# Transpose-back and layer-norm statistics phase: source of the statistics and the semaphores around the PSUM tile

A Trainium2 kernel in raw Bass, reviewed for correctness before it was run.

## The reference

~~~python
import numpy as np
import jax
import jax.numpy as jnp
def _softmax(x, axis=-1):
    return jax.nn.softmax(x, axis=axis)
def _gelu(x):
    return jax.nn.gelu(x, approximate=True)
def _silu(x):
    return jax.nn.silu(x)
def _sigmoid(x):
    return jax.nn.sigmoid(x)
def _layernorm(x, axis=-1, eps=1e-05):
    m = jnp.mean(x, axis=axis, keepdims=True)
    v = jnp.var(x, axis=axis, keepdims=True)
    return (x - m) / jnp.sqrt(v + eps)
def _scatter_add(tgt, idx, src, axis=0):
    return tgt.at[idx].add(src)
def _segment_sum(src, seg, n):
    return jax.ops.segment_sum(src, seg, n)
kernel_name = 'mk_gnn_resnorm_d2_gnn_r8_6657ee'
def setup_inputs(seed: int=0):
    np.random.seed(seed)
    _w = jnp.asarray
    def _rec_inputs():
        import jax
        import jax.numpy as jnp
        _gk = jax.random.key(seed)
        x = -0.000202 + 1 * jax.random.normal(jax.random.fold_in(_gk, 1), (6250, 128), jnp.float32)
        _s = jax.random.randint(jax.random.fold_in(_gk, 2), (100000,), 0, 6250, jnp.int32)
        _d = jax.random.randint(jax.random.fold_in(_gk, 3), (100000,), 0, 6250, jnp.int32)
        _loop = jnp.arange(6250, dtype=jnp.int32)
        src = jnp.concatenate([_s, _d, _loop])
        dst = jnp.concatenate([_d, _s, _loop])
        _o = jnp.argsort(dst, stable=True)
        src = src[_o]
        dst = dst[_o]
        edge_type_9 = jax.random.randint(jax.random.fold_in(_gk, 13), (206250,), 0, 9, jnp.int32)
        return (x, src, dst, edge_type_9)
    x, src, dst, edge_type_9 = _rec_inputs()
    def _L0_gnn_setup():
        import jax, jax.numpy as jnp
        import numpy as np
        NUM_EDGE_TYPES = 8
        HIDDEN = 128
        N_NODES = 6250
        N_EDGES = 75000
        def _gru_cell(x, h, W_ih, W_hh, b_ih, b_hh):
            H = h.shape[-1]
            gi = x @ W_ih.T + b_ih
            gh = h @ W_hh.T + b_hh
            i_r, i_z, i_n = (gi[:, :H], gi[:, H:2 * H], gi[:, 2 * H:])
            h_r, h_z, h_n = (gh[:, :H], gh[:, H:2 * H], gh[:, 2 * H:])
            r = jax.nn.sigmoid(i_r + h_r)
            z = jax.nn.sigmoid(i_z + h_z)
            n = jnp.tanh(i_n + r * h_n)
            return (1.0 - z) * n + z * h
        key = jax.random.key(seed)
        ks = jax.random.split(key, 10)
        H = HIDDEN
        h = jax.random.normal(ks[0], (N_NODES, H), dtype=jnp.float32)
        edge_index = jax.random.randint(ks[1], (2, N_EDGES), 0, N_NODES, dtype=jnp.int32)
        edge_type = jax.random.randint(ks[2], (N_EDGES,), 0, NUM_EDGE_TYPES + 1, dtype=jnp.int32)
        s = 1.0 / np.sqrt(H)
        W_msg = jax.random.uniform(ks[3], (H, H), jnp.float32, -s, s)
        b_msg = jax.random.uniform(ks[4], (H,), jnp.float32, -s, s)
        edge_embed = jax.random.normal(ks[5], (NUM_EDGE_TYPES + 1, H), dtype=jnp.float32)
        W_ih = jax.random.uniform(ks[6], (3 * H, H), jnp.float32, -s, s)
        W_hh = jax.random.uniform(ks[7], (3 * H, H), jnp.float32, -s, s)
        b_ih = jax.random.uniform(ks[8], (3 * H,), jnp.float32, -s, s)
        b_hh = jax.random.uniform(ks[9], (3 * H,), jnp.float32, -s, s)
        return {'h': h, 'edge_index': edge_index, 'edge_type': edge_type, 'num_nodes': N_NODES, 'W_msg': W_msg, 'b_msg': b_msg, 'edge_embed': edge_embed, 'W_ih': W_ih, 'W_hh': W_hh, 'b_ih': b_ih, 'b_hh': b_hh}
    _L0_gnn_all = _L0_gnn_setup()
    _L0_gnn_in = {k: v for k, v in _L0_gnn_all.items() if k in ('W_msg', 'b_msg', 'edge_embed', 'W_ih', 'W_hh', 'b_ih', 'b_hh')}
    del _L0_gnn_all
    def _L1_gnn_setup():
        import jax, jax.numpy as jnp
        import numpy as np
        NEG_SLOPE = 0.2
        key = jax.random.key(seed)
        k1, k2, k3, k4, k5 = jax.random.split(key, 5)
        N, D, E = (1250, 128, 80000)
        feat = jax.random.normal(k1, (N, D), dtype=jnp.float32)
        fc_weight = jax.random.normal(k2, (D, D), dtype=jnp.float32) / jnp.sqrt(jnp.float32(D))
        attn = jax.random.normal(k3, (1, 1, D), dtype=jnp.float32) * 0.1
        eps = jnp.zeros((1,), dtype=jnp.float32)
        src = jax.random.randint(k4, (E,), 0, N, dtype=jnp.int32)
        dst = jax.random.randint(k5, (E,), 0, N, dtype=jnp.int32)
        return {'feat': feat, 'fc_weight': fc_weight, 'attn': attn, 'eps': eps, 'src': src, 'dst': dst}
    _L1_gnn_all = _L1_gnn_setup()
    _L1_gnn_in = {k: v for k, v in _L1_gnn_all.items() if k in ('fc_weight', 'attn', 'eps')}
    del _L1_gnn_all
    return {'x': x, 'src': src, 'dst': dst, 'edge_type_9': edge_type_9, 'L0_gnn_W_msg': _L0_gnn_in['W_msg'], 'L0_gnn_b_msg': _L0_gnn_in['b_msg'], 'L0_gnn_edge_embed': _L0_gnn_in['edge_embed'], 'L0_gnn_W_ih': _L0_gnn_in['W_ih'], 'L0_gnn_W_hh': _L0_gnn_in['W_hh'], 'L0_gnn_b_ih': _L0_gnn_in['b_ih'], 'L0_gnn_b_hh': _L0_gnn_in['b_hh'], 'L1_gnn_fc_weight': _L1_gnn_in['fc_weight'], 'L1_gnn_attn': _L1_gnn_in['attn'], 'L1_gnn_eps': _L1_gnn_in['eps']}
def reference(x, src, dst, edge_type_9, L0_gnn_W_msg, L0_gnn_b_msg, L0_gnn_edge_embed, L0_gnn_W_ih, L0_gnn_W_hh, L0_gnn_b_ih, L0_gnn_b_hh, L1_gnn_fc_weight, L1_gnn_attn, L1_gnn_eps):
    import jax
    import jax.numpy as jnp
    def _L0_gnn_ref(h, edge_index, edge_type, num_nodes, W_msg, b_msg, edge_embed, W_ih, W_hh, b_ih, b_hh):
        import jax, jax.numpy as jnp
        import numpy as np
        NUM_EDGE_TYPES = 8
        HIDDEN = 128
        N_NODES = 6250
        N_EDGES = 75000
        def _gru_cell(x, h, W_ih, W_hh, b_ih, b_hh):
            H = h.shape[-1]
            gi = x @ W_ih.T + b_ih
            gh = h @ W_hh.T + b_hh
            i_r, i_z, i_n = (gi[:, :H], gi[:, H:2 * H], gi[:, 2 * H:])
            h_r, h_z, h_n = (gh[:, :H], gh[:, H:2 * H], gh[:, 2 * H:])
            r = jax.nn.sigmoid(i_r + h_r)
            z = jax.nn.sigmoid(i_z + h_z)
            n = jnp.tanh(i_n + r * h_n)
            return (1.0 - z) * n + z * h
        src = edge_index[0]
        dst = edge_index[1]
        src_h = h[src] @ W_msg.T + b_msg
        emb = edge_embed[jnp.clip(edge_type, 0, NUM_EDGE_TYPES)]
        msg = src_h + emb
        messages = jax.ops.segment_sum(msg, dst, num_segments=num_nodes)
        h_new = _gru_cell(messages, h[:num_nodes], W_ih, W_hh, b_ih, b_hh)
        result = jnp.zeros_like(h).at[:num_nodes].set(h_new)
        return result
    def _L1_gnn_ref(feat, fc_weight, attn, eps, src, dst):
        import jax, jax.numpy as jnp
        import numpy as np
        NEG_SLOPE = 0.2
        N = feat.shape[0]
        proj = feat @ fc_weight.T
        el = proj[src]
        er = proj[dst]
        a = attn.reshape(-1)
        e = jnp.sum(jax.nn.leaky_relu(el + er, NEG_SLOPE) * a, axis=-1)
        gate = jax.nn.sigmoid(jnp.sum(el * er, axis=-1))
        w = jax.nn.sigmoid(e * gate)
        msg = feat[src] * w[:, None]
        neigh_sum = jax.ops.segment_sum(msg, dst, num_segments=N)
        deg = jax.ops.segment_sum(jnp.ones_like(w), dst, num_segments=N)
        neigh = neigh_sum / jnp.maximum(deg, 1.0)[:, None]
        rst = (1.0 + eps[0]) * feat + neigh
        return rst
    edge_index = jnp.stack([src, dst])
    x = _layernorm(x + _L0_gnn_ref(x, edge_index, edge_type_9, 6250, L0_gnn_W_msg, L0_gnn_b_msg, L0_gnn_edge_embed, L0_gnn_W_ih, L0_gnn_W_hh, L0_gnn_b_ih, L0_gnn_b_hh), axis=-1)
    x = _layernorm(x + _L1_gnn_ref(x, L1_gnn_fc_weight, L1_gnn_attn, L1_gnn_eps, src, dst), axis=-1)
    return x
_drawn_inputs = setup_inputs
def setup_inputs(seed=0):
    import zlib
    import numpy as np
    out = dict(_drawn_inputs(seed))
    spreads = {}
    factors = {'L0_gnn_b_ih': 8.0, 'L0_gnn_b_hh': 8.0, 'L1_gnn_fc_weight': 2.898, 'L1_gnn_attn': 3.083}
    for name, (base, spread) in spreads.items():
        noise = np.random.default_rng([zlib.crc32(name.encode()), seed]).standard_normal(out[name].shape)
        drawn = base * np.exp(spread * noise) if base else spread * noise
        out[name] = jnp.asarray(drawn.astype(out[name].dtype))
    for name, factor in factors.items():
        out[name] = (out[name] * factor).astype(out[name].dtype)
    return out
~~~

## The kernel before

This version failed with a data race:

~~~text
PsumBankConflict: PSUM bank conflict (core 0): DVE READ(y_ps) and the earlier Activation READ(y_ps) both use PSUM bank 0, partitions 0-31, and nothing orders them: the earlier instruction is Activation instruction #83 and engine DVE is only synchronized with Activation instructions through #82. Two engines may not access one 2048-byte PSUM bank within the same 32-partition quadrant at the same time, reads included and whether or not their bytes overlap (here partitions 0-111 on Activation and 0-111 on DVE): the bank is one single-ported RAM per partition and the hardware does not arbitrate. On trn2 the NEFF runs to completion and NRT reports TRAINIUM_NC_ERROR_TYPE_PSUM_COLLISION (NRT_EXEC_COMPLETED_WITH_ERR, code 1004), a colliding read can return corrupted data and a colliding Activation or DVE write is mostly dropped; measured for every pairing of a PE write, an Activation read or write and a DVE read or write in one block, clean across quadrants and across banks. Order the two with a semaphore wait, or put them on different banks. (neuron-cc's scheduler fences such pairs, in a pass concourse does not run; Tile serializes the accesses to each PSUM bank.)
Prior Instruction I-1018 : ACT TensorCopy out=[dt.float32@nodes_set:R[Activation_tmp_1025][[7168, 112], [1, 512]]] in=[dt.float32@y_ps_set:[[512, 112], [1, 512]]]  update:S[y_copied]++1
[cut]
~~~

Parts that the change does not touch are left out, as marked.

~~~python
from contextlib import ExitStack, contextmanager
import concourse.bass as bass
from concourse import mybir
F32 = mybir.dt.float32
BF16 = mybir.dt.bfloat16
I32 = mybir.dt.int32
ALU = mybir.AluOpType
ACT = mybir.ActivationFunctionType
AX = mybir.AxisListType
RMAX = bass.bass_isa.ReduceOp.max
P = 128
CHUNK = 7
NC = 4
GROUP = CHUNK * NC
NODES = 112
QUAD = 4
LN_EPS = 1e-5
LEAK = 0.2
FAR = 1.0e6
def graph_layers(nc, x, src, dst, edge_type, W_msg, b_msg, edge_embed, W_ih, W_hh, b_ih, b_hh,
                 fc_weight, attn, eps, out):
    N, D = x.shape
    E = src.shape[0]
    NT = edge_embed.shape[0]
    assert D == P and W_ih.shape == (3 * D, D)
    NG = -(-E // (P * GROUP))
    TILES = NG * GROUP
    QN = QUAD * NODES
    NQ = 2 * (-(-N // (2 * QN)))
    NTL = NQ * QUAD
    NPAD = max(NTL * NODES, N + P)
    MAXB = NG * (-(-N // P))
    WIDE = max(NPAD, NTL * D)
    rows = nc.dram_tensor("rows", [NPAD, 2 * D], F32).ap()
    parts = nc.dram_tensor("parts", [NPAD, 3 * D], BF16).ap()
    with ExitStack() as whole:
        def sb(name, shape, dt, ctx=whole):
            return ctx.enter_context(nc.sbuf_tensor(name, shape, dt))
        def psum(name, shape, dt, ctx):
            return ctx.enter_context(nc.psum_tensor(name, shape, dt))
        def sem(name):
            return whole.enter_context(nc.semaphore(name))
        nodes = sb("nodes", [NODES, NTL, D], F32)
        work = sb("work", [P, WIDE], F32)
        sums = sb("sums", [P, NPAD], F32)
# ... lines 46 to 63 left out
        rdeg = sb("rdeg", [NODES, NTL], F32)
        stats = sb("stats", [NODES, QUAD, 6], F32)
        moments = sb("moments", [NODES, NTL, 2], F32)
        rstd = sb("rstd", [NODES, NTL], F32)
# ... lines 68 to 77 left out
        with ExitStack() as ph:
# ... lines 79 to 111 left out
            with nc.Block() as block:
                @block.sync
                def _(sp):
# ... lines 115 to 129 left out
                    if ft:
                        sp.dma_start(nodes[:, 0:ft, :], x[0:ft * NODES, :].rearrange("(t p) f -> p t f", p=NODES)
                                     ).then_inc(nodes_in, 16)
                    if fr:
                        sp.dma_start(nodes[0:fr, ft, :], x[ft * NODES:N, :]).then_inc(nodes_in, 16)
                    sp.wait_ge(zeros_done, 2)
                    for r in range(NTL * NODES, NPAD, P):
# ... lines 137 to 179 left out
                def _(dve):
# ... lines 181 to 183 left out
                    dve.memset(type_i[:, last], 0).then_inc(pads_done, 1)
                    dve.memset(nodes[:, ft:NTL, :], 0.0).then_inc(pads_done, 1)
                    dve.memset(work[:, 0:2 * D], 0.0).then_inc(zeros_done, 1)
                    dve.memset(sums[:], 0.0).then_inc(zeros_done, 1)
# ... lines 188 to 212 left out
                    dve.tensor_scalar(ext[:, 0:NG], ext[:, 0:NG], -1.0, None, ALU.mult).then_inc(ext_done, 1)
                    dve.wait_ge(ext_reduced, 1)
                    dve.tensor_scalar(first_f[:], ext_all[:, 0:NG], -1.0, None, ALU.mult)
                    dve.tensor_scalar(first_i[:], ext_all[:, 0:NG], -1.0, None, ALU.mult)
                    dve.tensor_tensor(span_f[:], ext_all[:, NG:2 * NG], ext_all[:, 0:NG], ALU.add).then_inc(prep, 1)
                    dve.wait_ge(prep, 4)
                    dve.tensor_copy(span_i[:], span_f[:]).then_inc(prep, 1)
                    dve.wait_ge(prep, 5)
                    dve.tensor_single_scalar(win_i[:], span_i[:], 7, ALU.arith_shift_right).then_inc(prep, 1)
                    dve.wait_ge(prep, 6)
                    dve.tensor_scalar(nwin_i[:], win_i[:], 1.0, None, ALU.add)
        with ExitStack() as ph:
            got = sb("got0", [P, NC, CHUNK, D], F32, ph)
            hot = sb("hot0", [P, NC, CHUNK, P], F32, ph)
            kind = sb("kind", [P, NC, CHUNK, NT], F32, ph)
            xt_ps = psum("xt_ps", [P, 512], F32, ph)
            sum_ps = psum("sum_ps", [P, 512], F32, ph)
            cnt_ps = psum("cnt_ps", [P, 512], F32, ph)
            idx_in = [sem(f"idx_in0_{c}") for c in range(NC)]
            gathered = [sem(f"gathered0_{c}") for c in range(NC)]
            hot_done = sem("hot_done0")
            summed = sem("summed0")
            added = sem("added0")
            dl_done = sem("dl_done0")
            xt_done = sem("xt_done")
            xt_copied = sem("xt_copied")
            with nc.Block() as block:
                @block.sync
                def _(sp):
                    with every_body(sp, sp.alloc_register("k_sp0")) as (g, j, k):
                        for c in range(NC):
                            sp.wait_ge(summed, NC * k + c + 1)
                            sp.dma_start(idx[:, c, :], src_tab[:, bass.ds(g * GROUP + c * CHUNK, CHUNK)]
                                         ).then_inc(idx_in[c], 16)
                @block.gpsimd
                def _(pool):
                    with every_body(pool, pool.alloc_register("k_pool0")) as (g, j, k):
                        for c in range(NC):
                            pool.wait_ge(idx_in[c], 16 * k + 16)
                            for i in range(CHUNK):
                                pool.indirect_dma_start(
                                    got[:, c, i, :], None, x,
                                    bass.IndirectOffsetOnAxis(ap=idx[:, c, i:i + 1], axis=0)
                                ).then_inc(gathered[c], 16)
                @block.vector
                def _(dve):
                    count = dve.alloc_register("k_dve0")
                    dve.reg_mov(count, 0)
                    dve.sem_inc(added, 2)
                    where = dve.alloc_register("where_dve0")
                    with dve.Fori(0, NG) as g:
                        nw = dve.value_load(nwin_i[0:1, bass.ds(g, 1)], min_val=1, max_val=-(-N // P))
                        base = dve.value_load(first_i[0:1, bass.ds(g, 1)], min_val=0, max_val=N - 1)
                        dve.reg_mov(where, base)
                        k0 = dve.snap(count, min_val=0, max_val=MAXB)
                        dve.tensor_scalar(dl[:], dst_f[:, bass.ds(g * GROUP, GROUP)],
                                          first_f[:, bass.ds(g, 1)], None, ALU.subtract).then_inc(dl_done, 1)
                        dve.wait_ge(dl_done, k0 + g + 1)
                        with dve.Fori(0, nw) as j:
                            k = dve.snap(count, min_val=0, max_val=MAXB)
                            for c in range(NC):
                                dve.wait_ge(summed, NC * k + c + 1)
                                dve.tensor_tensor(
                                    kind[:, c, :, :],
                                    type_f[:, bass.ds(g * GROUP + c * CHUNK, CHUNK)].unsqueeze(2)
                                    .to_broadcast([P, CHUNK, NT]),
                                    iota_f[:, 0:NT].unsqueeze(1).to_broadcast([P, CHUNK, NT]), ALU.is_equal)
                                dve.tensor_tensor(
                                    hot[:, c, :, :],
                                    iota_f[:].unsqueeze(1).to_broadcast([P, CHUNK, P]),
                                    dl[:, c * CHUNK:(c + 1) * CHUNK].unsqueeze(2).to_broadcast([P, CHUNK, P]),
                                    ALU.is_equal).then_inc(hot_done, 1)
                            dve.wait_ge(hot_done, NC * k + NC)
                            dve.tensor_scalar(dl[:], dl[:], float(P), None, ALU.subtract).then_inc(dl_done, 1)
                            dve.wait_ge(dl_done, k + g + 2)
                            dve.wait_ge(summed, NC * k + 2 * NC)
                            dve.wait_ge(added, 2 * k + 2)
                            at = dve.snap(where, min_val=0, max_val=N - 1)
                            dve.tensor_tensor(sums[:, bass.ds(at, P)], sums[:, bass.ds(at, P)],
                                              sum_ps[:, 0:P], ALU.add).then_inc(added, 1)
                            dve.tensor_tensor(counts[:, bass.ds(at, P)], counts[:, bass.ds(at, P)],
                                              cnt_ps[0:NT, 0:P], ALU.add).then_inc(added, 1)
                            dve.reg_add(where, where, P)
                            dve.reg_add(count, count, 1)
                @block.scalar
                def _(act):
                    act.sem_inc(xt_copied, 1)
                    with act.Fori(0, NQ) as q:
                        act.wait_ge(xt_done, q + 1)
                        act.copy(work[:, bass.ds(q * QN, QN)], xt_ps[:, 0:QN]).then_inc(xt_copied, 1)
                @block.tensor
                def _(pe):
                    for q in range(NQ):
                        pe.wait_ge(xt_copied, q + 1)
                        for i in range(QUAD):
                            t = pe.transpose(xt_ps[:, i * NODES:(i + 1) * NODES],
                                             nodes[:, q * QUAD + i, :],
                                             ident[0:NODES, 0:NODES])
                        t.then_inc(xt_done, 1)
                    pe.sem_inc(summed, NC)
                    with every_body(pe, pe.alloc_register("k_pe0")) as (g, j, k):
                        pe.wait_ge(added, 2 * k + 2)
                        for c in range(NC):
                            pe.wait_ge(gathered[c], 16 * CHUNK * k + 16 * CHUNK)
                            pe.wait_ge(hot_done, NC * k + c + 1)
                            for i in range(CHUNK):
                                n = c * CHUNK + i
                                pe.matmul(cnt_ps[0:NT, 0:P], kind[:, c, i, :], hot[:, c, i, :],
                                          start=(n == 0), stop=(n == GROUP - 1))
                                mm = pe.matmul(sum_ps[:, 0:P], got[:, c, i, :], hot[:, c, i, :],
                                               start=(n == 0), stop=(n == GROUP - 1))
                            mm.then_inc(summed, 1)
        with ExitStack() as ph:
            msg = sb("msg", [P, QN], F32, ph)
            r_s = sb("r_s", [P, QN], F32, ph)
            z_s = sb("z_s", [P, QN], F32, ph)
            n_s = sb("n_s", [P, QN], F32, ph)
            t_s = sb("t_s", [P, QN], F32, ph)
            d_s = sb("d_s", [P, QN], F32, ph)
            msg_ps = psum("msg_ps", [P, 512], F32, ph)
            r_ps = psum("r_ps", [P, 512], F32, ph)
            z_ps = psum("z_ps", [P, 512], F32, ph)
            i_ps = psum("i_ps", [P, 512], F32, ph)
            h_ps = psum("h_ps", [P, 512], F32, ph)
            msg_done = sem("msg_done")
            msg_copied = sem("msg_copied")
            gates = sem("gates")
            r_done = sem("r_done")
            z_done = sem("z_done")
            pre_done = sem("pre_done")
            n_done = sem("n_done")
            y_done = sem("y_done")
            with nc.Block() as block:
                @block.tensor
                def _(pe):
                    pe.sem_inc(gates, 3)
                    with pe.Fori(0, NQ) as q:
                        cols = bass.ds(q * QN, QN)
                        pe.wait_ge(msg_copied, q + 1)
                        pe.matmul(msg_ps[:, 0:QN], wT[:, 0, :], sums[:, cols], start=True, stop=False)
                        pe.matmul(msg_ps[:, 0:QN], table[:], counts[:, cols], start=False, stop=True
                                  ).then_inc(msg_done, 1)
                        pe.wait_ge(z_done, q + 1)
                        pe.wait_ge(pre_done, 2 * q + 2)
                        pe.matmul(r_ps[:, 0:QN], wT[:, 5, :], work[:, cols], start=True, stop=False)
                        pe.matmul(z_ps[:, 0:QN], wT[:, 6, :], work[:, cols], start=True, stop=False)
                        pe.matmul(h_ps[:, 0:QN], wT[:, 7, :], work[:, cols], start=True, stop=True)
                        pe.wait_ge(msg_copied, q + 2)
                        pe.matmul(r_ps[:, 0:QN], wT[:, 2, :], msg[:], start=False, stop=True).then_inc(gates, 1)
                        pe.matmul(i_ps[:, 0:QN], wT[:, 4, :], msg[:], start=True, stop=True).then_inc(gates, 1)
                        pe.matmul(z_ps[:, 0:QN], wT[:, 3, :], msg[:], start=False, stop=True).then_inc(gates, 1)
                @block.scalar
                def _(act):
                    act.sem_inc(msg_copied, 1)
                    act.sem_inc(z_done, 1)
                    with act.Fori(0, NQ) as q:
                        act.wait_ge(msg_done, q + 1)
                        act.wait_ge(gates, 3 * q + 3)
                        act.copy(msg[:], msg_ps[:, 0:QN]).then_inc(msg_copied, 1)
                        act.wait_ge(gates, 3 * q + 4)
                        act.activation(r_s[:], r_ps[:, 0:QN], ACT.Sigmoid, bias=brz[:, 0:1]).then_inc(r_done, 1)
                        act.wait_ge(gates, 3 * q + 6)
                        act.wait_ge(y_done, 4 * q + 4)
                        act.activation(z_s[:], z_ps[:, 0:QN], ACT.Sigmoid, bias=brz[:, 1:2]).then_inc(z_done, 1)
                        act.wait_ge(pre_done, 2 * q + 4)
                        act.activation(n_s[:], t_s[:], ACT.Tanh, bias=bih[:, 2:3]).then_inc(n_done, 1)
                @block.vector
                def _(dve):
                    dve.sem_inc(pre_done, 2)
                    dve.sem_inc(y_done, 4)
                    with dve.Fori(0, NQ) as q:
                        cols = bass.ds(q * QN, QN)
                        dve.wait_ge(r_done, q + 1)
                        dve.wait_ge(gates, 3 * q + 5)
                        dve.scalar_tensor_tensor(out=t_s[:], in0=h_ps[:, 0:QN], scalar=bhh[:, 2:3], in1=r_s[:],
                                                 op0=ALU.add, op1=ALU.mult).then_inc(pre_done, 1)
                        dve.wait_ge(pre_done, 2 * q + 3)
                        dve.tensor_tensor(t_s[:], t_s[:], i_ps[:, 0:QN], ALU.add).then_inc(pre_done, 1)
                        dve.wait_ge(n_done, q + 1)
                        dve.wait_ge(z_done, q + 2)
                        dve.tensor_tensor(d_s[:], work[:, cols], n_s[:], ALU.subtract).then_inc(y_done, 1)
                        dve.wait_ge(y_done, 4 * q + 5)
                        dve.tensor_tensor(d_s[:], d_s[:], z_s[:], ALU.mult).then_inc(y_done, 1)
                        dve.wait_ge(y_done, 4 * q + 6)
                        dve.tensor_tensor(d_s[:], d_s[:], n_s[:], ALU.add).then_inc(y_done, 1)
                        dve.wait_ge(y_done, 4 * q + 7)
                        dve.tensor_tensor(work[:, cols], work[:, cols], d_s[:], ALU.add).then_inc(y_done, 1)
        with ExitStack() as ph:
            y_ps = psum("y_ps", [NODES, QUAD, D], F32, ph)
            deg_ps = psum("deg_ps", [NODES, 512], F32, ph)
            y_turned = sem("y_turned")
            y_copied = sem("y_copied")
            stats_done = sem("stats_done")
            aggr_done = sem("aggr_done")
            spread = sem("spread0")
            with nc.Block() as block:
                @block.tensor
                def _(pe):
                    for q in range(NQ):
                        pe.wait_ge(y_copied, q + 1)
                        pe.wait_ge(stats_done, QUAD * q + QUAD)
                        for i in range(QUAD):
                            tile = q * QUAD + i
                            pe.matmul(deg_ps[:, tile:tile + 1], counts[:, tile * NODES:(tile + 1) * NODES],
                                      ones[:], start=True, stop=True)
                            t = pe.transpose(y_ps[:, i, :], work[:, tile * NODES:(tile + 1) * NODES], ident[:])
                        t.then_inc(y_turned, 1)
                @block.scalar
                def _(act):
                    act.sem_inc(y_copied, 1)
                    with act.Fori(0, NQ) as q:
                        act.wait_ge(y_turned, q + 1)
                        act.copy(nodes[:, bass.ds(q * QUAD, QUAD), :], y_ps[:]).then_inc(y_copied, 1)
                    act.wait_ge(spread, 1)
                    act.activation(rstd[:], rstd[:], ACT.Sqrt).then_inc(spread, 1)
                @block.vector
                def _(dve):
                    dve.sem_inc(stats_done, QUAD)
                    dve.sem_inc(aggr_done, QUAD)
                    with dve.Fori(0, NQ) as q:
                        dve.wait_ge(y_turned, q + 1)
                        dve.wait_ge(aggr_done, QUAD * q + QUAD)
                        for i in range(QUAD):
                            dve.bn_stats(stats[:, i, :], y_ps[:, i, :]).then_inc(stats_done, 1)
                        for i in range(QUAD):
                            dve.wait_ge(stats_done, QUAD * q + QUAD + i + 1)
                            dve.bn_aggr(moments[:, bass.ds(q * QUAD + i, 1), :].squeeze(1), stats[:, i, :]
                                        ).then_inc(aggr_done, 1)
                    dve.wait_ge(aggr_done, NTL + QUAD)
                    dve.tensor_scalar(rstd[:], moments[:, :, 1], LN_EPS, None, ALU.add).then_inc(spread, 1)
                    dve.tensor_scalar(rdeg[:], deg_ps[:, 0:NTL], 1.0, None, ALU.max).then_inc(stats_done, 1)
                    dve.wait_ge(stats_done, NTL + QUAD + 1)
                    dve.reciprocal(rdeg[:], rdeg[:])
                    dve.wait_ge(spread, 2)
                    dve.reciprocal(rstd[:], rstd[:])
        proj = work[0:NODES, 0:NTL * D].rearrange("p (t f) -> p t f", f=D)
        with ExitStack() as ph:
            f_s = sb("f_s", [P, 2, QN], F32, ph)
            rest = sb("rest", [NODES, 2, QUAD, D], F32, ph)
            split = sb("split", [NODES, 2, QUAD, 3, D], BF16, ph)
            f_ps = psum("f_ps", [P, 2, 512], F32, ph)
            p_ps = psum("p_ps", [NODES, 2, QUAD, D], F32, ph)
            normed = sem("normed")
            f_turned = sem("f_turned")
            f_copied = sem("f_copied")
            p_done = sem("p_done")
            p_copied = sem("p_copied")
            cut = sem("cut")
            feat_out = sem("feat_out")
            proj_out = sem("proj_out")
            parts_out = [sem(f"parts_out{b}") for b in range(2)]
            rows_q = rows[0:NTL * NODES, :].rearrange("(t p) f -> p t f", p=NODES)
            parts_q = parts[0:NTL * NODES, :].rearrange("(t p) (s f) -> p t s f", p=NODES, s=3)
            with nc.Block() as block:
                @block.vector
                def _(dve):
                    with dve.Fori(0, NQ) as q:
                        for i in range(QUAD):
                            t = bass.ds(q * QUAD + i, 1)
                            dve.tensor_scalar(nodes[:, t, :].squeeze(1), nodes[:, t, :].squeeze(1),
                                              moments[:, t, 0], rstd[:, t], ALU.subtract, ALU.mult
                                              ).then_inc(normed, 1)
                    with dve.Fori(0, NQ // 2) as h:
                        for b in range(2):
                            q = h * 2 + b
                            pr = proj[:, bass.ds(q * QUAD, QUAD), :]
                            dve.wait_ge(p_copied, q + 3)
                            dve.wait_ge(parts_out[b], 16 * h + 16)
                            dve.tensor_copy(split[:, b, :, 0, :], pr).then_inc(cut, 1)
                            dve.wait_ge(cut, 4 * q + 1)
                            dve.tensor_tensor(rest[:, b, :, :], pr, split[:, b, :, 0, :], ALU.subtract
                                              ).then_inc(cut, 1)
                            dve.wait_ge(cut, 4 * q + 2)
                            dve.tensor_copy(split[:, b, :, 1, :], rest[:, b, :, :]).then_inc(cut, 1)
                            dve.wait_ge(cut, 4 * q + 3)
                            dve.tensor_tensor(split[:, b, :, 2, :], rest[:, b, :, :], split[:, b, :, 1, :],
                                              ALU.subtract).then_inc(cut, 1)
                @block.tensor
                def _(pe):
                    pe.sem_inc(p_done, 2)
                    for h in range(NQ // 2):
                        for b in range(2):
                            q = h * 2 + b
                            pe.wait_ge(normed, QUAD * q + QUAD)
                            pe.wait_ge(f_copied, q + 1)
                            for i in range(QUAD):
                                t = pe.transpose(f_ps[:, b, i * NODES:(i + 1) * NODES],
                                                 nodes[:, q * QUAD + i, :],
                                                 ident[0:NODES, 0:NODES])
                            t.then_inc(f_turned, 1)
                            pe.wait_ge(f_copied, q + 3)
                            pe.wait_ge(p_copied, q + 1)
                            for i in range(QUAD):
                                mm = pe.matmul(p_ps[:, b, i, :], f_s[:, b, i * NODES:(i + 1) * NODES], wT[:, 1, :],
                                               start=True, stop=True)
                            mm.then_inc(p_done, 1)
                @block.scalar
                def _(act):
                    act.sem_inc(f_copied, 2)
                    act.sem_inc(p_copied, 2)
                    with act.Fori(0, NQ // 2) as h:
                        for b in range(2):
                            q = h * 2 + b
                            act.wait_ge(f_turned, q + 1)
                            act.wait_ge(p_done, q + 1)
                            act.copy(f_s[:, b, :], f_ps[:, b, 0:QN]).then_inc(f_copied, 1)
                            act.wait_ge(p_done, q + 3)
                            act.copy(proj[:, bass.ds(q * QUAD, QUAD), :], p_ps[:, b, :, :]).then_inc(p_copied, 1)
                @block.sync
                def _(sp):
                    for b in range(2):
                        sp.sem_inc(parts_out[b], 16)
                    with sp.Fori(0, NQ // 2) as h:
                        for b in range(2):
                            q = h * 2 + b
                            t = bass.ds(q * QUAD, QUAD)
                            sp.wait_ge(normed, QUAD * q + QUAD)
                            sp.dma_start(rows_q[:, t, D:2 * D], nodes[:, t, :]).then_inc(feat_out, 16)
                            sp.wait_ge(p_copied, q + 3)
                            sp.dma_start(rows_q[:, t, 0:D], proj[:, t, :]).then_inc(proj_out, 16)
                            sp.wait_ge(cut, 4 * q + 4)
                            sp.dma_start(parts_q[:, t, :, :], split[:, b, :, :, :]).then_inc(parts_out[b], 16)
                    sp.wait_ge(feat_out, 16 * NQ)
                    sp.wait_ge(proj_out, 16 * NQ)
                    for b in range(2):
                        sp.wait_ge(parts_out[b], 16 * (NQ // 2) + 16)
        with ExitStack() as ph:
            got = sb("got1", [P, NC, CHUNK, 2 * D], F32, ph)
            hot = sb("hot1", [P, NC, CHUNK, P], BF16, ph)
            hot_t = sb("hot_t", [P, 2, CHUNK, P], BF16, ph)
            whot = sb("whot", [P, 2, CHUNK, P], F32, ph)
            win_in = sb("win_in", [P, 3, D], BF16, ph)
            win = sb("win", [P, 3, D], BF16, ph)
            s_s = sb("s_s", [P, CHUNK, D], F32, ph)
            l_s = sb("l_s", [P, CHUNK, D], F32, ph)
            pr_s = sb("pr_s", [P, CHUNK, D], F32, ph)
            q_s = sb("q_s", [P, NC, CHUNK], F32, ph)
            e_s = sb("e_s", [P, NC, CHUNK], F32, ph)
            gate_s = sb("gate_s", [P, NC, CHUNK], F32, ph)
            eg_s = sb("eg_s", [P, NC, CHUNK], F32, ph)
            w_s = sb("w_s", [P, NC, CHUNK], F32, ph)
            hot_ps = psum("hot_ps", [P, 2, 1024], BF16, ph)
            er_ps = psum("er_ps", [P, 2, 1024], F32, ph)
            sum_ps = psum("sum_ps1", [P, 512], F32, ph)
            idx_in = [sem(f"idx_in1_{c}") for c in range(NC)]
            gathered = [sem(f"gathered1_{c}") for c in range(NC)]
            win_loaded = sem("win_loaded")
            win_copied = sem("win_copied")
            dl_done = sem("dl_done1")
            hot_done = sem("hot_done1")
            turned = sem("turned")
            hot_copied = sem("hot_copied")
            er_done = sem("er_done")
            s_done = sem("s_done")
            q_done = sem("q_done")
            l_done = sem("l_done")
            e_done = sem("e_done")
            gate_done = sem("gate_done")
            eg_done = sem("eg_done")
            w_done = sem("w_done")
            whot_done = sem("whot_done")
            summed = sem("summed1")
            bank_zero = sem("bank_zero")
            added = sem("added1")
            with nc.Block() as block:
                @block.sync
                def _(sp):
                    count = sp.alloc_register("k_sp1")
                    sp.reg_mov(count, 0)
                    where = sp.alloc_register("where_sp1")
                    with sp.Fori(0, NG) as g:
                        nw = sp.value_load(nwin_i[0:1, bass.ds(g, 1)], min_val=1, max_val=-(-N // P))
                        base = sp.value_load(first_i[0:1, bass.ds(g, 1)], min_val=0, max_val=N - 1)
                        sp.reg_mov(where, base)
                        with sp.Fori(0, nw) as j:
                            k = sp.snap(count, min_val=0, max_val=MAXB)
                            at = sp.snap(where, min_val=0, max_val=N - 1)
                            sp.wait_ge(win_copied, k + 1)
                            sp.dma_start(win_in[:].rearrange("p s f -> p (s f)"), parts[bass.ds(at, P), :]
                                         ).then_inc(win_loaded, 16)
                            for c in range(NC):
                                sp.wait_ge(summed, NC * k + c + 1)
                                sp.dma_start(idx[:, c, :], src_tab[:, bass.ds(g * GROUP + c * CHUNK, CHUNK)]
                                             ).then_inc(idx_in[c], 16)
                            sp.reg_add(where, where, P)
                            sp.reg_add(count, count, 1)
                @block.gpsimd
                def _(pool):
                    with every_body(pool, pool.alloc_register("k_pool1")) as (g, j, k):
                        for c in range(NC):
                            pool.wait_ge(idx_in[c], 16 * k + 16)
                            for i in range(CHUNK):
                                pool.indirect_dma_start(
                                    got[:, c, i, :], None, rows,
                                    bass.IndirectOffsetOnAxis(ap=idx[:, c, i:i + 1], axis=0)
                                ).then_inc(gathered[c], 16)
                @block.vector
                def _(dve):
                    def one_hot(c, k):
                        dve.wait_ge(whot_done, NC * k + c + 1)
                        dve.tensor_tensor(
                            hot[:, c, :, :],
                            iota_f[:].unsqueeze(1).to_broadcast([P, CHUNK, P]),
                            dl[:, c * CHUNK:(c + 1) * CHUNK].unsqueeze(2).to_broadcast([P, CHUNK, P]),
                            ALU.is_equal).then_inc(hot_done, 1)
                    def add_body(at, k):
                        dve.wait_ge(summed, NC * k + NC)
                        dve.tensor_tensor(sums[:, bass.ds(at, P)], sums[:, bass.ds(at, P)],
                                          sum_ps[:, 0:P], ALU.add).then_inc(added, 1)
                    dve.memset(sums[:], 0.0).then_inc(bank_zero, 1)
                    dve.memset(sum_ps[:, 0:P], 0.0).then_inc(bank_zero, 1)
                    dve.wait_ge(bank_zero, 2)
                    dve.sem_inc(q_done, 2)
                    count = dve.alloc_register("k_dve1")
                    dve.reg_mov(count, 0)
                    where = dve.alloc_register("where_dve1")
                    before = dve.alloc_register("before_dve1")
                    dve.reg_mov(before, 0)
                    with dve.Fori(0, NG) as g:
                        nw = dve.value_load(nwin_i[0:1, bass.ds(g, 1)], min_val=1, max_val=-(-N // P))
                        base = dve.value_load(first_i[0:1, bass.ds(g, 1)], min_val=0, max_val=N - 1)
                        dve.reg_mov(where, base)
                        k0 = dve.snap(count, min_val=0, max_val=MAXB)
                        dve.tensor_scalar(dl[:], dst_f[:, bass.ds(g * GROUP, GROUP)],
# ... lines 637 to 745 left out
        with ExitStack() as ph:
# ... lines 747 to 753 left out
            S = 2 + 2 * QUAD
            with nc.Block() as block:
# ... lines 756 to 768 left out
                def _(dve):
                    dve.sem_inc(steps, 1)
                    with dve.Fori(0, NQ) as q:
# ... lines 772 to 777 left out
                        dve.wait_ge(steps, S * q + 2)
                        dve.scalar_tensor_tensor(out=nodes[:, t, :], in0=nodes[:, t, :], scalar=c_x[:],
                                                 in1=mean_s[:], op0=ALU.mult, op1=ALU.add).then_inc(steps, 1)
                        dve.wait_ge(steps, S * q + 3)
                        for i in range(QUAD):
                            dve.bn_stats(stats[:, i, :], nodes[:, bass.ds(q * QUAD + i, 1), :].squeeze(1)
                                         ).then_inc(steps, 1)
                        for i in range(QUAD):
                            dve.wait_ge(steps, S * q + 4 + i)
                            dve.bn_aggr(moments[:, bass.ds(q * QUAD + i, 1), :].squeeze(1), stats[:, i, :]
                                        ).then_inc(steps, 1)
                    dve.wait_ge(steps, S * NQ + 1)
# ... lines 790 to 793 left out
                    with dve.Fori(0, NTL) as t:
                        one = bass.ds(t, 1)
                        dve.tensor_scalar(nodes[:, one, :].squeeze(1), nodes[:, one, :].squeeze(1),
                                          moments[:, one, 0], rstd[:, one], ALU.subtract, ALU.mult
                                          ).then_inc(finished, 1)
                @block.sync
                def _(sp):
                    at, n = 0, 0
                    while at < ft:
                        m = min(2 * QUAD, ft - at)
                        sp.wait_ge(finished, at + m)
                        sp.dma_start(out[at * NODES:(at + m) * NODES, :].rearrange("(t p) f -> p t f", p=NODES),
                                     nodes[:, at:at + m, :]).then_inc(stored, 16)
                        at, n = at + m, n + 1
                    if fr:
                        sp.wait_ge(finished, ft + 1)
                        sp.dma_start(out[ft * NODES:N, :], nodes[0:fr, ft, :]).then_inc(stored, 16)
                        n += 1
                    sp.wait_ge(stored, 16 * n)
_INS = ['x', 'src', 'dst', 'edge_type_9', 'L0_gnn_W_msg', 'L0_gnn_b_msg', 'L0_gnn_edge_embed', 'L0_gnn_W_ih',
        'L0_gnn_W_hh', 'L0_gnn_b_ih', 'L0_gnn_b_hh', 'L1_gnn_fc_weight', 'L1_gnn_attn', 'L1_gnn_eps']
def kernel(**inputs):
# ... lines 816 to 821 left out
    for name in _INS:
        a = _np.ascontiguousarray(inputs[name])
        arrays[f"in_{name}_dram"] = a
        args.append(nc.dram_tensor(f"in_{name}_dram", a.shape, _mybir.dt.from_np(a.dtype), kind="ExternalInput").ap())
    out = nc.dram_tensor("out_0_dram", inputs['x'].shape, _mybir.dt.float32, kind="ExternalOutput").ap()
# ... lines 827 to 830 left out
~~~

## The change

After the GRU layer, the phase turns the residual sum back to node-major layout, copies it into `nodes`, and takes the mean and variance of each node for the layer norm. Only ScalarE now reads the transposed tile `y_ps` from PSUM. VectorE takes its statistics from the SBUF copy once ScalarE has signalled it through `y_copied`. TensorE therefore needs only the copy's semaphore before it refills the bank, and its wait on `stats_done` is dropped.

~~~diff
--- before.py
+++ after.py
@@ -409,9 +409,8 @@
                 @block.tensor
                 def _(pe):
                     for q in range(NQ):
                         pe.wait_ge(y_copied, q + 1)
-                        pe.wait_ge(stats_done, QUAD * q + QUAD)
                         for i in range(QUAD):
                             tile = q * QUAD + i
                             pe.matmul(deg_ps[:, tile:tile + 1], counts[:, tile * NODES:(tile + 1) * NODES],
                                       ones[:], start=True, stop=True)
@@ -429,12 +428,12 @@
                 def _(dve):
                     dve.sem_inc(stats_done, QUAD)
                     dve.sem_inc(aggr_done, QUAD)
                     with dve.Fori(0, NQ) as q:
-                        dve.wait_ge(y_turned, q + 1)
+                        dve.wait_ge(y_copied, q + 2)
                         dve.wait_ge(aggr_done, QUAD * q + QUAD)
                         for i in range(QUAD):
-                            dve.bn_stats(stats[:, i, :], y_ps[:, i, :]).then_inc(stats_done, 1)
+                            dve.bn_stats(stats[:, i, :], nodes[:, bass.ds(q * QUAD + i, 1), :].squeeze(1)).then_inc(stats_done, 1)
                         for i in range(QUAD):
                             dve.wait_ge(stats_done, QUAD * q + QUAD + i + 1)
                             dve.bn_aggr(moments[:, bass.ds(q * QUAD + i, 1), :].squeeze(1), stats[:, i, :]
                                         ).then_inc(aggr_done, 1)
~~~

## The check

The check is the build for the chip, then a run in the instruction-level simulator with its race detector on. The run must end, and the outputs must be finite and agree with the reference within bounds. The ways it can end:

A. it passes
B. a data race: two accesses to the same memory (SBUF, PSUM or DRAM) that nothing orders, a PSUM bank conflict among them
C. a semaphore race: a wait that different increments can meet, or an increment or clear that is not ordered with a wait and can change what the wait sees
D. deadlock or hang: instructions wait on each other for ever, whether the build finds the cycle, the simulator stops, or the run times out
E. NaN or inf turns up in an output or on the way
F. wrong values: finite, but they differ from the reference by more than the check allows
G. a read of memory that was never written or still holds another tile's data, or an access out of bounds
H. the build refuses the kernel: no space, an operand or instruction that the hardware rules do not allow, or a check of the builder such as low-precision accumulation
I. the chip stops the program with an error

## The review, before the run

**`y_ps` (one bank: 4 × 128 fp32 = 2048 bytes).** TensorE writes it and only `act.copy(nodes[:, bass.ds(q * QUAD, QUAD), :], y_ps[:])` reads it.
- Read after write: ACT waits `y_turned >= q + 1`, which the last of the four transposes increments.
- Refill: TensorE waits `y_copied >= q + 1`. The semaphore starts at 1 from `act.sem_inc`, so trip q needs copy q-1.
- VectorE no longer touches this bank, so the reported ACT/DVE pair is gone. The removed `stats_done` wait protected only VectorE's former read.

**`nodes`.** ACT writes tiles 4q..4q+3 and `bn_stats` reads them after `dve.wait_ge(y_copied, q + 2)`. Copy 0 takes the semaphore from 1 to 2, so trip 0 waits for its own copy. With NQ = 14, the last wait is 15 = 1 + 14. Each trip writes different tiles, so ACT may run ahead of VectorE without overwriting anything unread.

**`deg_ps`.** This is the place in the edit to doubt, because VectorE lost its direct wait on TensorE. The final read is `dve.tensor_scalar(rdeg[:], deg_ps[:, 0:NTL], ...)`.
- VectorE has by then met `y_copied >= 15`. ACT's last increment follows `y_turned >= 14`, which sits on a transpose issued after the last degree matmul. The chain PE → ACT → DVE closes.
- Earlier phases already rest on such chains: `idx` is refilled after `summed`, although Pool's gather was its reader.
- `deg_ps` has a bank of its own. Each `start=True` clears written-bits and not data, as the Trainium skill's "PSUM — Partial Sum Buffer" states, so earlier columns survive.

**`stats_done`.** 4 + 56 = 60 after the loop, and the `rdeg` instruction makes 61 = NTL + QUAD + 1, which is the wait. Inside the loop, 4q + 4 + i + 1 is met by exactly the i-th `bn_stats`. All increments come from VectorE in order.

**`aggr_done` and `stats`.** Trip q waits 4q + 4, so the previous four `bn_aggr` are finished before `stats` is overwritten. The end wait of 60 matches.

**`spread`.** DVE 1, ACT waits 1 and raises it to 2, DVE waits 2. No cycle: PE needs ACT's previous copy, ACT needs PE, and DVE holds nobody in the loop.

**Operand form.** `nodes[:, bass.ds(q * QUAD + i, 1), :].squeeze(1)` is [112, 128]. The closing layer norm already feeds `bn_stats` this way, and it passed the build.

**Later phases, which the earlier run never reached.**
- Projection: `f_ps` and `p_ps` take two banks each and ACT is their only reader. `f_copied` starts at 2, so q+1 frees the same half two trips back and q+3 means this trip's copy. `p_copied` and `p_done` work out the same way.
- `cut` rises by 4 per trip against waits of 4q+1 to 4q+4. `parts_out[b]` has only one DMA in flight per buffer, since the next needs VectorE to pass `16 * h + 16`.
- `proj` aliases `work`, last read by TensorE in the previous block. This rests on the block boundary, as the earlier phases do.
- Window bounds: at most 6249 + 128 = 6377, within NPAD = 6378.
- Final norm: S = 10 per trip, 1 + 10·14 against `S * NQ + 1`. ft = 55 and fr = 90 cover 6250 rows.

**Numerics.** `work` holds x + n + z(x - n), matching the reference. Padding nodes get variance plus eps and a degree clamped to 1. Three bf16 parts carry `proj` almost exactly.

**Least trust.** The second edge phase (`er_ps`, `hot_ps`, delayed `sum_ps` addition) is mostly left out and has not yet run under the detector after this point. The visible allocation uses seven banks, and the names suggest one reader per bank, but the waits cannot be read. The changed phase itself leaves nothing open.

Chances: A 77%, B 9%, C 2%, D 2%, E 1%, F 5%, G 2%, H 1%, I 1%.

Forecast: A

## The result

The version passed the check.

## Why

**The fault that was removed.** In the earlier version `act.copy(..., y_ps[:])` and `dve.bn_stats(stats[:, i, :], y_ps[:, i, :])` both started after `y_turned`, and nothing ordered one against the other. `y_ps` is [112, 4, 128] in fp32, exactly one 2048-byte bank. The tool reported the two reads as a PSUM bank conflict and stated that reads count, whether or not their bytes overlap. After the change only ScalarE reads `y_ps`, so the reported pair no longer exists.

**The new source of the statistics.** VectorE reads `nodes` behind `dve.wait_ge(y_copied, q + 2)`. `act.sem_inc(y_copied, 1)` supplies 1 before any copy, so trip 0 needs 2, which only copy 0 gives. The last trip, q = 13, needs 15 = 1 + 14.
- With `q + 1`, trip 0 would be met by that first increment. VectorE could then read tiles of `nodes` while ScalarE overwrites them, or read the values from before the copy (not run).
- ScalarE may run ahead, but each copy writes its own four tiles, so it never touches tiles still being read.

**The refill of `y_ps`.** TensorE keeps `pe.wait_ge(y_copied, q + 1)`. For q ≥ 1 this means copy q-1 has finished reading. The deleted `stats_done` wait protected VectorE's read of the bank, and that read is gone. Deleting the wait while leaving `bn_stats` on `y_ps` would have let the next transposes overwrite the tile under VectorE (not run).

**`deg_ps`.** VectorE formerly had a direct wait on TensorE through `y_turned`. Now the order of the `rdeg` read runs through ScalarE:
- the last `t.then_inc(y_turned, 1)` sits on a transpose that follows every degree matmul in program order, and the TensorE page of the Trainium skill says matmuls complete in that order;
- ScalarE's last copy waits for `y_turned` at 14 before it raises `y_copied` to 15;
- VectorE waits for 15 before it leaves the loop.

The pass shows that the detector accepts this two-step chain. If TensorE had issued the degree matmuls after the transpose that carries the increment, the last of them would lie outside the chain (not run).

**The counts that stayed.** `stats_done` has lost its waiter on TensorE, but VectorE still uses it:
- it starts at 4, and `QUAD * q + QUAD + i + 1` is reached by exactly the i-th `bn_stats` of trip q;
- it ends at 60, and the `rdeg` instruction makes it 61, the value of `NTL + QUAD + 1`.

Removing `dve.sem_inc(stats_done, QUAD)` along with TensorE's wait would have left the first `bn_aggr` waiting for 5 with at most 4 available (not run). `aggr_done` ends at 4 + 56 = 60, as the final wait asks. Before each trip overwrites `stats`, it also shows that the previous four `bn_aggr` are finished.

**What the evidence does not settle.** The failing run and the passing run differ only by this edit, so the edit as a whole was enough for this check. They do not show whether ordering the two PSUM reads with a wait would have done as well. The second edge phase passed with the rest, but most of its waits are left out above, so which lines keep `er_ps`, `hot_ps` and the delayed `sum_ps` addition in order cannot be told in full from this page.

## On a chip

The pass does not show the accuracy of ScalarE's Sigmoid, Tanh and Sqrt on silicon: the Trainium skill's "ScalarE: Activation LUTs" describes them as table fits with per-function error budgets and advises measuring. How closely the simulator follows those tables is not shown, and no chip run of this version is shown.

## The review in hindsight

The forecast was right. The deciding step was to follow both halves of the edit together: VectorE no longer touches `y_ps`, so the deleted wait had nothing left to protect, and `q + 2` against the initial increment of 1 makes each trip wait for its own copy.

The review also looked for what the replaced `y_turned` wait had covered besides `y_ps`. It found `deg_ps` and closed the order through ScalarE with the counts 14 and 15. That was the one side effect of the edit that its changed lines do not name.

Its remaining doubt went to the second edge phase, whose waits are mostly left out above. Holding back some chance there was reasonable, and the run found no fault in it. No real flaw shows in the argument.

## What to carry to other kernels

When two engines read one PSUM bank, order them, or let one engine read it and give the other the SBUF copy behind that copy's semaphore; two reads alone can collide when they meet in one 32-partition quadrant of the bank. When a wait is removed or replaced, list every buffer it protected, including ones it covered only because of program order, and trace a new chain for each. Count the initial increments when choosing the new threshold, so that a wait for a trip's own data is not met by them.
